# A complete raw-Bass cross-attention and binarised-FFN layer: eight batches pipelined over five engines, split float32r matmuls, and a checked fast softmax with an exact fallback

A Trainium2 kernel in raw Bass, reviewed for correctness before it was run.

## The reference

~~~python
import numpy as np
import jax
import jax.numpy as jnp
def _softmax(x, axis=-1):
    return jax.nn.softmax(x, axis=axis)
def _gelu(x):
    return jax.nn.gelu(x, approximate=True)
def _silu(x):
    return jax.nn.silu(x)
def _sigmoid(x):
    return jax.nn.sigmoid(x)
def _layernorm(x, axis=-1, eps=1e-05):
    m = jnp.mean(x, axis=axis, keepdims=True)
    v = jnp.var(x, axis=axis, keepdims=True)
    return (x - m) / jnp.sqrt(v + eps)
def _scatter_add(tgt, idx, src, axis=0):
    return tgt.at[idx].add(src)
def _segment_sum(src, seg, n):
    return jax.ops.segment_sum(src, seg, n)
kernel_name = 'mk_xattn_ffn_d1_seqx_r4_ad1975'
def setup_inputs(seed: int=0):
    np.random.seed(seed)
    _w = jnp.asarray
    def _rec_inputs():
        import jax
        import jax.numpy as jnp
        _rk = jax.random.key(seed)
        x = -0.0003929 + 0.9999 * jax.random.normal(jax.random.fold_in(_rk, 1), (8, 512, 256), jnp.float32)
        _lenS = 512 - jax.random.randint(jax.random.fold_in(_rk, 7), (8,), 0, max(1, 512 // 4) + 1, jnp.int32)
        _lenS2 = 1024 - jax.random.randint(jax.random.fold_in(_rk, 8), (8,), 0, max(1, 1024 // 4) + 1, jnp.int32)
        _ctx_1024P = jax.random.normal(jax.random.fold_in(_rk, 11), (8, 16, 256), jnp.float32)
        _ctx_1024c = jax.random.dirichlet(jax.random.fold_in(_rk, 511), 0.3 * jnp.ones((16,), jnp.float32), (8, 1024))
        _ctx_1024t = jnp.einsum('bsk,bkd->bsd', _ctx_1024c, _ctx_1024P)
        _ctx_1024t = _ctx_1024t * jax.lax.rsqrt(jnp.mean(jnp.square(_ctx_1024t)) + 1e-12) * 0.953939
        ctx_1024 = 0.00208318 + 0.999174 * (_ctx_1024t + 0.3 * jax.random.normal(jax.random.fold_in(_rk, 611), (8, 1024, 256), jnp.float32))
        _validS = jnp.arange(512)[None, :] < _lenS[:, None]
        _validS2 = jnp.arange(1024)[None, :] < _lenS2[:, None]
        _causal = jnp.tril(jnp.ones((512, 512), dtype=bool))
        mask_BxSxS2_ff0 = jnp.where(jnp.ones((8, 512, 1024), dtype=bool), 0.0, -1000000000.0).astype(jnp.float32)
        return (x, ctx_1024, mask_BxSxS2_ff0)
    x, ctx_1024, mask_BxSxS2_ff0 = _rec_inputs()
    def _L0_xattn_setup():
        import jax, jax.numpy as jnp
        import numpy as np
        NUM_HEADS = 16
        DIM = 256
        key = jax.random.key(seed)
        ks = jax.random.split(key, 12)
        B, N, T, C = (4, 1024, 77, DIM)
        s = 1.0 / np.sqrt(C)
        return {'hidden_states': jax.random.normal(ks[0], (B, N, C), jnp.float32), 'encoder_hidden_states': jax.random.normal(ks[1], (B, T, C), jnp.float32), 'attention_mask': jnp.zeros((B, N, T), jnp.float32), 'Wq': jax.random.normal(ks[2], (C, C), jnp.float32) * s, 'bq': jnp.zeros((C,), jnp.float32), 'Wk': jax.random.normal(ks[3], (C, C), jnp.float32) * s, 'bk': jnp.zeros((C,), jnp.float32), 'Wv': jax.random.normal(ks[4], (C, C), jnp.float32) * s, 'bv': jnp.zeros((C,), jnp.float32), 'Wo': jax.random.normal(ks[5], (C, C), jnp.float32) * s, 'bo': jnp.zeros((C,), jnp.float32)}
    _L0_xattn_all = _L0_xattn_setup()
    _L0_xattn_in = {k: v for k, v in _L0_xattn_all.items() if k in ('Wq', 'bq', 'Wk', 'bk', 'Wv', 'bv', 'Wo', 'bo')}
    del _L0_xattn_all
    def _L0_ffn_setup():
        import jax, jax.numpy as jnp
        import numpy as np
        def _binarize(w):
            alpha = jax.lax.stop_gradient(jnp.mean(jnp.abs(w), axis=1, keepdims=True))
            bw = alpha * jnp.sign(w)
            return w + jax.lax.stop_gradient(bw - w)
        key = jax.random.key(seed)
        k1, k2, k3, k4, k5 = jax.random.split(key, 5)
        D, H = (256, 1024)
        x = jax.random.normal(k1, (64, 196, D), dtype=jnp.float32)
        w1 = jax.random.normal(k2, (H, D), dtype=jnp.float32) * 0.02
        b1 = jax.random.normal(k3, (H,), dtype=jnp.float32) * 0.02
        w2 = jax.random.normal(k4, (D, H), dtype=jnp.float32) * 0.02
        b2 = jax.random.normal(k5, (D,), dtype=jnp.float32) * 0.02
        return {'x': x, 'w1': w1, 'b1': b1, 'w2': w2, 'b2': b2}
    _L0_ffn_all = _L0_ffn_setup()
    _L0_ffn_in = {k: v for k, v in _L0_ffn_all.items() if k in ('w1', 'b1', 'w2', 'b2')}
    del _L0_ffn_all
    return {'x': x, 'ctx_1024': ctx_1024, 'mask_BxSxS2_ff0': mask_BxSxS2_ff0, 'L0_xattn_Wq': _L0_xattn_in['Wq'], 'L0_xattn_bq': _L0_xattn_in['bq'], 'L0_xattn_Wk': _L0_xattn_in['Wk'], 'L0_xattn_bk': _L0_xattn_in['bk'], 'L0_xattn_Wv': _L0_xattn_in['Wv'], 'L0_xattn_bv': _L0_xattn_in['bv'], 'L0_xattn_Wo': _L0_xattn_in['Wo'], 'L0_xattn_bo': _L0_xattn_in['bo'], 'L0_ffn_w1': _L0_ffn_in['w1'], 'L0_ffn_b1': _L0_ffn_in['b1'], 'L0_ffn_w2': _L0_ffn_in['w2'], 'L0_ffn_b2': _L0_ffn_in['b2']}
def reference(x, ctx_1024, mask_BxSxS2_ff0, L0_xattn_Wq, L0_xattn_bq, L0_xattn_Wk, L0_xattn_bk, L0_xattn_Wv, L0_xattn_bv, L0_xattn_Wo, L0_xattn_bo, L0_ffn_w1, L0_ffn_b1, L0_ffn_w2, L0_ffn_b2):
    import jax
    import jax.numpy as jnp
    def _L0_xattn_ref(hidden_states, encoder_hidden_states, attention_mask, Wq, bq, Wk, bk, Wv, bv, Wo, bo):
        import jax, jax.numpy as jnp
        import numpy as np
        NUM_HEADS = 16
        DIM = 256
        B, N, C = hidden_states.shape
        T = encoder_hidden_states.shape[1]
        H = NUM_HEADS
        D = C // H
        q = (hidden_states @ Wq.T + bq).reshape(B, N, H, D).transpose(0, 2, 1, 3)
        k = (encoder_hidden_states @ Wk.T + bk).reshape(B, T, H, D).transpose(0, 2, 1, 3)
        v = (encoder_hidden_states @ Wv.T + bv).reshape(B, T, H, D).transpose(0, 2, 1, 3)
        scale = 1.0 / jnp.sqrt(jnp.asarray(D, q.dtype))
        scores = jnp.einsum('bhnd,bhtd->bhnt', q, k) * scale + attention_mask[:, None, :, :]
        attn = jax.nn.softmax(scores, axis=-1)
        out = jnp.einsum('bhnt,bhtd->bhnd', attn, v)
        out = out.transpose(0, 2, 1, 3).reshape(B, N, C)
        return out @ Wo.T + bo
    def _L0_ffn_ref(x, w1, b1, w2, b2):
        import jax, jax.numpy as jnp
        import numpy as np
        def _binarize(w):
            alpha = jax.lax.stop_gradient(jnp.mean(jnp.abs(w), axis=1, keepdims=True))
            bw = alpha * jnp.sign(w)
            return w + jax.lax.stop_gradient(bw - w)
        bw1 = _binarize(w1)
        h = jnp.einsum('bsd,hd->bsh', x, bw1) + b1
        h = jax.nn.gelu(h, approximate=False)
        bw2 = _binarize(w2)
        out = jnp.einsum('bsh,dh->bsd', h, bw2) + b2
        return out
    x = x + _L0_xattn_ref(_layernorm(x, axis=-1), ctx_1024, mask_BxSxS2_ff0, L0_xattn_Wq, L0_xattn_bq, L0_xattn_Wk, L0_xattn_bk, L0_xattn_Wv, L0_xattn_bv, L0_xattn_Wo, L0_xattn_bo)
    x = x + _L0_ffn_ref(_layernorm(x, axis=-1), L0_ffn_w1, L0_ffn_b1, L0_ffn_w2, L0_ffn_b2)
    return x
_drawn_inputs = setup_inputs
def setup_inputs(seed=0):
    import zlib
    import numpy as np
    out = dict(_drawn_inputs(seed))
    spreads = {'L0_xattn_bq': (0.0, 0.401),
     'L0_xattn_bk': (0.0, 0.8),
     'L0_xattn_bv': (0.0, 0.1),
     'L0_xattn_bo': (0.0, 0.1)}
    factors = {'L0_ffn_b1': 8.0, 'L0_ffn_b2': 3.356}
    for name, (base, spread) in spreads.items():
        noise = np.random.default_rng([zlib.crc32(name.encode()), seed]).standard_normal(out[name].shape)
        drawn = base * np.exp(spread * noise) if base else spread * noise
        out[name] = jnp.asarray(drawn.astype(out[name].dtype))
    for name, factor in factors.items():
        out[name] = (out[name] * factor).astype(out[name].dtype)
    return out
~~~

## The kernel

A first version; none has passed the check yet.

The kernel runs layernorm, 16-head cross-attention, residual, layernorm and the sign-weight FFN for all eight batches in one program, with semaphores written by hand. Projections and the probability-value product stay in fp32. Scores and FFN matmuls use float32r with each data operand split into a high and a low part. The fast path omits the mask and the row maximum, and counts nonzero mask entries, out-of-range sums and non-finite results. If any count is off, a flag sends every engine through an exact masked softmax that recomputes the output.

~~~python
import numpy as np
import concourse.bass as bass
from concourse import mybir
from contextlib import ExitStack
F32 = mybir.dt.float32
F32R = mybir.dt.float32r
I32 = mybir.dt.int32
ALU = mybir.AluOpType
ACT = mybir.ActivationFunctionType
AX = mybir.AxisListType
P = 128
NB, S, T, D = 8, 512, 1024, 256
NH, DH, HID = 16, 16, 1024
CT = D // P
ST = S // P
KC = T // P
HC = HID // P
NG = 4
GH = NH // NG
NPAIR = NH // 2
SCALE = 0.25
EPS = 1e-5
SUM_LO, SUM_HI = 2.0 ** -30, 2.0 ** 30
A_USES = 6
B_USES = 2 * NG * KC
X_USES = 2 * NH * ST
M_READY, M_FREE = 12, 6
T_READY, T_FREE = 5, 3
STACK = 16 * 16
def layer(nc, x, ctx_t, mask, wq_t, wk_t, wv_t, wo_t, bq, bk, bv_row, bo_row, w1, w1_t, w2_t, b1, b2_row,
          ident_in, halves_in, out):
    es = ExitStack()
    with es:
        def sb(name, shape, dt=F32):
            return es.enter_context(nc.sbuf_tensor(name, shape, dt))
        def sem(name):
            return es.enter_context(nc.semaphore(name))
        ident = sb("ident", [P, P])
        halves = sb("halves", [P, 2])
        zero = sb("zero", [P, 1])
        mean_w = sb("mean_w", [P, P])
        wq, wk, wv, wo = (sb(n, [P, CT, D]) for n in ("wq", "wk", "wv", "wo"))
        w1_sign = sb("w1_sign", [P, CT, HID], F32R)
        w2_sign = sb("w2_sign", [P, HC, D], F32R)
        bq_s, bk_s = sb("bq_s", [P, CT]), sb("bk_s", [P, CT])
        b1_s, alpha1 = sb("b1_s", [P, HC]), sb("alpha1", [P, HC])
        bv_s, bo_s, b2_s, alpha2 = (sb(n, [P, D]) for n in ("bv_s", "bo_s", "b2_s", "alpha2"))
        stage = sb("stage", [P, ST, T])
        w1t_raw = stage[:, 0:2, :]
        w2t_raw = stage[:, 2:4, :]
        ctx_s = sb("ctx_s", [P, CT, T])
        xn = sb("xn", [P, ST, D])
        xnT = sb("xnT", [P, CT, S])
        q_split = sb("q_split", [P, 2, CT, S])
        k_split = sb("k_split", [P, 2, CT, T])
        probsT = k_split[:].rearrange("p a t (b n) -> p (a t b) n", n=S)
        q_stack = sb("q_stack", [P, NPAIR, S], F32R)
        k_stack = sb("k_stack", [P, NPAIR, T], F32R)
        v_aug = sb("v_aug", [P, KC, 2, NH // 2, 32])
        probs = sb("probs", [P, 4, T])
        attn_e, attn_o = sb("attn_e", [P, S]), sb("attn_o", [P, S])
        sums, rsum, attn_u = sb("sums", [P, S]), sb("rsum", [P, S]), sb("attn_u", [P, S])
        attnT = sb("attnT", [P, CT, S])
        y = sb("y", [P, ST, D])
        xn2 = sb("xn2", [P, ST, D])
        xh, xl = sb("xh", [P, CT, S], F32R), sb("xl", [P, CT, S], F32R)
        hf = sb("hf", [P, 2, S])
        hh, hl = sb("hh", [P, 2, S], F32R), sb("hl", [P, 2, S], F32R)
        bn, mv = sb("bn", [P, ST, 6]), sb("mv", [P, ST, 2])
        var, rstd, minus_half = sb("var", [P, ST]), sb("rstd", [P, ST]), sb("minus_half", [P, ST])
        row_max = sb("row_max", [P, 1])
        found = sb("found", [P, NB, 8])
        small = sb("small", [P, 5])
        bad, bad2, bad_all, dve_idle, pool_idle = (small[:, k:k + 1] for k in range(5))
        flag = sb("flag", [P, 1], I32)
        slot = [es.enter_context(nc.psum_tensor(f"slot{i}", [P, 2 * S], F32)) for i in range(2)]
        acc = [es.enter_context(nc.psum_tensor(f"acc{i}", [P, S], F32)) for i in range(2)]
        bank = [es.enter_context(nc.psum_tensor(f"bank{i}", [P, S], F32)) for i in range(2)]
        x0_loaded, w_loaded, wv_loaded = sem("x0_loaded"), sem("w_loaded"), sem("wv_loaded")
        const_loaded, ffn_loaded = sem("const_loaded"), sem("ffn_loaded")
        x_loaded, ctx_loaded, res_loaded = sem("x_loaded"), sem("ctx_loaded"), sem("res_loaded")
        mask_loaded, mask_used = sem("mask_loaded"), sem("mask_used")
        mean_w_set, exponent_set, abs_ready, signs_ready = sem("mean_w_set"), sem("exponent_set"), sem("abs_ready"), sem("signs_ready")
        var_ready, rstd_ready = sem("var_ready"), sem("rstd_ready")
        xn_ready, xn2_ready = sem("xn_ready"), sem("xn2_ready")
        stack_ready = [sem(f"stack_ready{p}") for p in range(NPAIR)]
        slot_ready, slot_free = sem("slot_ready"), [sem("slot0_free"), sem("slot1_free")]
        acc_ready, acc_free = sem("acc_ready"), [sem("acc0_free"), sem("acc1_free")]
        bank_ready, bank_free = sem("bank_ready"), [sem("bank0_free"), sem("bank1_free")]
        attn_ready, h_split, out_ready, out_stored = sem("attn_ready"), sem("h_split"), sem("out_ready"), sem("out_stored")
        pool_ticks = sem("pool_ticks")
        max_ready, exact_probs = sem("max_ready"), sem("exact_probs")
        dve_done, bad_ready, bad_summed, flag_ready = sem("dve_done"), sem("bad_ready"), sem("bad_summed"), sem("flag_ready")
        block = es.enter_context(nc.Block())
        @block.sync
        def _(sp):
            sp.dma_start(wq[:], wq_t).then_inc(w_loaded, 16)
            sp.dma_start(wk[:], wk_t).then_inc(w_loaded, 16)
            sp.dma_start(wv[:], wv_t).then_inc(wv_loaded, 16)
            sp.dma_start(bv_s[:], bv_row).then_inc(wv_loaded, 16)
            sp.dma_start(stage[:, 2:4, :].rearrange("p a n -> p (a n)"), w2_t).then_inc(ffn_loaded, 16)
            sp.dma_start(probs[:, 2:4, :].rearrange("p a n -> p (a n)"), w1).then_inc(ffn_loaded, 16)
            sp.dma_start(stage[:, 0:2, :], w1_t).then_inc(ffn_loaded, 16)
            sp.dma_start(b1_s[:], b1).then_inc(ffn_loaded, 16)
            sp.dma_start(wo[:], wo_t).then_inc(ffn_loaded, 16)
            sp.dma_start(bo_s[:], bo_row).then_inc(ffn_loaded, 16)
            sp.dma_start(b2_s[:], b2_row).then_inc(ffn_loaded, 16)
            def build_stacks(freed):
                sp.wait_ge(slot_free[0], freed + 2)
                sp.wait_ge(slot_free[1], freed + 2)
                for p in range(NPAIR):
                    for a in range(2):
                        t, row = divmod((2 * p + a) * DH, P)
                        for r in range(4):
                            to = slice(64 * a + 16 * r, 64 * a + 16 * r + DH)
                            sp.dma_start(q_stack[to, p, :].bitcast(F32),
                                         q_split[row:row + DH, r // 2, t, :]).then_inc(stack_ready[p], 16)
                            sp.dma_start(k_stack[to, p, :].bitcast(F32),
                                         k_split[row:row + DH, r % 2, t, :]).then_inc(stack_ready[p], 16)
            build_stacks(0)
            with sp.Fori(0, NB - 1) as n:
                build_stacks((A_USES + B_USES) // 2 * n + (A_USES + B_USES) // 2)
            sp.wait_ge(flag_ready, 1)
            with sp.If(sp.value_load(flag[0:1, 0:1]) != 0):
                with sp.Fori(0, NB) as i:
                    build_stacks((A_USES + X_USES) // 2 * i + (A_USES + B_USES) // 2 * NB)
        @block.gpsimd
        def _(pool):
            pool.dma_start(xn[:], x[0].rearrange("(m p) c -> p m c", p=P)).then_inc(x_loaded, 16)
            pool.dma_start(ident[:], ident_in).then_inc(x0_loaded, 16)
            pool.dma_start(ctx_s[:], ctx_t[0].rearrange("(t p) n -> p t n", p=P)).then_inc(ctx_loaded, 16)
            pool.dma_start(bq_s[:], bq).then_inc(const_loaded, 16)
            pool.dma_start(bk_s[:], bk).then_inc(const_loaded, 16)
            pool.dma_start(halves[:], halves_in).then_inc(const_loaded, 16)
            nc.gpsimd.memset(minus_half[:], -0.5).then_inc(exponent_set, 1)
            pool.wait_ge(exponent_set, 1)
            def hold(semaphore, value, ticks):
                if not (isinstance(ticks, int) and ticks == 0):
                    pool.wait_ge(pool_ticks, ticks)
                pool.wait_ge(semaphore, value)
                nc.gpsimd.tensor_tensor(pool_idle, minus_half[:, 0:1], minus_half[:, 0:1], ALU.mult
                                        ).then_inc(pool_ticks, 1)
            def power(k):
                pool.wait_ge(var_ready, k)
                nc.gpsimd.tensor_tensor(rstd[:], var[:], minus_half[:], ALU.pow).then_inc(rstd_ready, 1)
            def store(b, n, ticks):
                hold(out_ready, 2 * n + 2, ticks)
                pool.dma_start(out[b].rearrange("(m p) c -> p m c", p=P), xn2[:]).then_inc(out_stored, 16)
                hold(out_stored, 16 * n + 16, ticks + 1)
            def mask_part(b, n, part):
                pool.dma_start(stage[:, 0:2, :],
                               mask[b, part * 2 * P:(part + 1) * 2 * P, :].rearrange("(m p) k -> p m k", p=P)
                               ).then_inc(mask_loaded, 16)
            def batch(n, last):
                pool.dma_start(y[:], x[n].rearrange("(m p) c -> p m c", p=P)).then_inc(res_loaded, 16)
                if not last:
                    hold(slot_ready, (A_USES + B_USES) * n + A_USES, 4 * n + 1)
                    pool.dma_start(xn[:], x[n + 1].rearrange("(m p) c -> p m c", p=P)).then_inc(x_loaded, 16)
                    pool.dma_start(ctx_s[:], ctx_t[n + 1].rearrange("(t p) n -> p t n", p=P)).then_inc(ctx_loaded, 16)
                mask_part(n, n, 0)
                hold(mask_used, 2 * n + 1, 4 * n + (1 if last else 2))
                mask_part(n, n, 1)
                if not last:
                    power(2 * n + 2)
                    power(2 * n + 3)
                else:
                    power(2 * n + 2)
                store(n, n, 4 * n + (2 if last else 3))
            hold(exponent_set, 1, 0)
            power(1)
            pool.wait_ge(signs_ready, 1)
            with pool.Fori(0, NB - 1) as n:
                batch(n, False)
            batch(NB - 1, True)
            pool.wait_ge(flag_ready, 1)
            with pool.If(pool.value_load(flag[0:1, 0:1]) != 0):
                with pool.Fori(0, NB) as i:
                    pool.dma_start(xn[:], x[i].rearrange("(m p) c -> p m c", p=P)).then_inc(x_loaded, 16)
                    pool.dma_start(ctx_s[:], ctx_t[i].rearrange("(t p) n -> p t n", p=P)).then_inc(ctx_loaded, 16)
                    pool.dma_start(y[:], x[i].rearrange("(m p) c -> p m c", p=P)).then_inc(res_loaded, 16)
                    pool.dma_start(stage[:], mask[i].rearrange("(m p) k -> p m k", p=P)).then_inc(mask_loaded, 16)
                    power(2 * i + 2 * NB + 1)
                    power(2 * i + 2 * NB + 2)
                    store(i, i + NB, 2 * i + 4 * NB)
        @block.tensor
        def _(pe):
            def stage_a(n, used, freed, first=False):
                pe.wait_ge(xn_ready, n + 1)
                if not first:
                    pe.wait_ge(slot_free[0], freed)
                for c in range(CT):
                    for m in range(ST):
                        last = nc.tensor.transpose(slot[0][:, c * S + m * P:c * S + (m + 1) * P],
                                                   xn[:, m, c * P:(c + 1) * P], ident[:])
                last.then_inc(slot_ready, 1)
                if first:
                    pe.wait_ge(w_loaded, 32)
                else:
                    pe.wait_ge(slot_free[1], freed)
                pe.wait_ge(slot_free[0], freed + 1)
                for t in range(CT):
                    for c in range(CT):
                        last = nc.tensor.matmul(slot[1][:, t * S:(t + 1) * S], wq[:, c, t * P:(t + 1) * P],
                                                xnT[:, c, :], start=(c == 0), stop=(c == CT - 1))
                last.then_inc(slot_ready, 1)
                pe.wait_ge(ctx_loaded, 16 * n + 16)
                for t in range(CT):
                    if t == 1:
                        pe.wait_ge(slot_free[1], freed + 1)
                    for half in range(2):
                        for c in range(CT):
                            last = nc.tensor.matmul(slot[t][:, half * S:(half + 1) * S], wk[:, c, t * P:(t + 1) * P],
                                                    ctx_s[:, c, half * S:(half + 1) * S],
                                                    start=(c == 0), stop=(c == CT - 1))
                    last.then_inc(slot_ready, 1)
                if first:
                    pe.wait_ge(wv_loaded, 32)
                for v in range(2):
                    pe.wait_ge(slot_free[v], freed + 2)
                    for kk in range(KC // 2):
                        kc = v * (KC // 2) + kk
                        for c in range(CT):
                            last = nc.tensor.matmul(slot[v][:, kk * D:(kk + 1) * D], ctx_s[:, c, kc * P:(kc + 1) * P],
                                                    wv[:, c, :], start=(c == 0), stop=(c == CT - 1))
                    last.then_inc(slot_ready, 1)
            def values(n, j):
                g, kc = divmod(j, KC)
                if kc == 0:
                    pe.wait_ge(acc_free[g % 2], T_FREE * n + g // 2 + 1)
                for h in range(GH):
                    e = 2 * j + h // 2
                    last = nc.tensor.matmul(acc[g % 2][32 * h:32 * h + 32, :], v_aug[:, kc, g % 2, (g // 2) * GH + h, :],
                                            probs[:, e % 4, (h % 2) * S:(h % 2 + 1) * S],
                                            start=(kc == 0), stop=(kc == KC - 1))
                if kc == KC - 1:
                    last.then_inc(acc_ready, 1)
            def stage_b(n, freed):
                for j in range(NG * KC):
                    g, kc = divmod(j, KC)
                    for i in range(2):
                        p = 2 * g + i
                        if kc == 0:
                            pe.wait_ge(stack_ready[p], STACK * n + STACK)
                        pe.wait_ge(slot_free[i], freed + j)
                        for a in range(2):
                            last = nc.tensor.matmul(slot[i][:, a * S:(a + 1) * S],
                                                    k_stack[64 * a:64 * a + 64, p, kc * P:(kc + 1) * P],
                                                    q_stack[64 * a:64 * a + 64, p, :], start=True, stop=True)
                        last.then_inc(slot_ready, 1)
                    if j:
                        values(n, j - 1)
                for i in range(2):
                    pe.wait_ge(slot_free[i], freed + NG * KC)
                values(n, NG * KC - 1)
            def exact_b(n, i, freed):
                for hd in range(NH):
                    g, h = divmod(hd, GH)
                    p, a = divmod(hd, 2)
                    if a == 0:
                        pe.wait_ge(stack_ready[p], STACK * n + STACK)
                    for qi in range(ST):
                        k = hd * ST + qi
                        pe.wait_ge(slot_free[0], freed + k)
                        for half in range(2):
                            last = nc.tensor.matmul(slot[0][:, half * S:(half + 1) * S],
                                                    q_stack[64 * a:64 * a + 64, p, qi * P:(qi + 1) * P],
                                                    k_stack[64 * a:64 * a + 64, p, half * S:(half + 1) * S],
                                                    start=True, stop=True)
                        last.then_inc(slot_ready, 1)
                        pe.wait_ge(exact_probs, NH * ST * i + k + 1)
                        pe.wait_ge(slot_free[1], freed + k)
                        for kc in range(KC):
                            last = nc.tensor.transpose(slot[1][:, kc * P:(kc + 1) * P],
                                                       probs[:, 1, kc * P:(kc + 1) * P], ident[:])
                        last.then_inc(slot_ready, 1)
                    pe.wait_ge(slot_free[1], freed + (hd + 1) * ST)
                    if h == 0:
                        pe.wait_ge(acc_free[g % 2], T_FREE * n + g // 2 + 1)
                    for kc in range(KC):
                        last = nc.tensor.matmul(acc[g % 2][32 * h:32 * h + 32, :], v_aug[:, kc, g % 2, (g // 2) * GH + h, :],
                                                probsT[:, kc, :], start=(kc == 0), stop=(kc == KC - 1))
                    if h == GH - 1:
                        last.then_inc(acc_ready, 1)
            def stage_o(n):
                pe.wait_ge(attn_ready, 2 * n + 2)
                for m in range(ST):
                    if m % 2 == 0:
                        pe.wait_ge(bank_free[m // 2], M_FREE * n + 1)
                    for c in range(CT):
                        last = nc.tensor.matmul(bank[m // 2][:, (m % 2) * D:(m % 2 + 1) * D],
                                                attnT[:, c, m * P:(m + 1) * P], wo[:, c, :],
                                                start=(c == 0), stop=(c == CT - 1))
                    if m % 2:
                        last.then_inc(bank_ready, 1)
            def stage_f(n):
                pe.wait_ge(xn2_ready, n + 1)
                for c in range(CT):
                    pe.wait_ge(bank_free[c], M_FREE * n + 2)
                    for m in range(ST):
                        last = nc.tensor.transpose(bank[c][:, m * P:(m + 1) * P], xn2[:, m, c * P:(c + 1) * P], ident[:])
                    last.then_inc(bank_ready, 1)
                for c in range(CT):
                    pe.wait_ge(bank_free[c], M_FREE * n + 3)
                def up(m):
                    if m >= 2:
                        pe.wait_ge(bank_free[m % 2], M_FREE * n + 3 + m // 2)
                    k = 0
                    for part in (xh, xl):
                        for c in range(CT):
                            last = nc.tensor.matmul(bank[m % 2][:], w1_sign[:, c, m * P:(m + 1) * P], part[:, c, :],
                                                    start=(k == 0), stop=(k == 2 * CT - 1))
                            k += 1
                    last.then_inc(bank_ready, 1)
                up(0)
                up(1)
                for a in range(2):
                    pe.wait_ge(acc_free[a], T_FREE * n + 3)
                for m in range(HC):
                    pe.wait_ge(h_split, HC * n + m + 1)
                    for tok in range(ST):
                        for part in (hh, hl):
                            first = m == 0 and tok % 2 == 0 and part is hh
                            done = m == HC - 1 and tok % 2 == 1 and part is hl
                            last = nc.tensor.matmul(acc[tok // 2][:, (tok % 2) * D:(tok % 2 + 1) * D],
                                                    part[:, m % 2, tok * P:(tok + 1) * P], w2_sign[:, m, :],
                                                    start=first, stop=done, skip_group_check=True)
                    if m == HC - 1:
                        last.then_inc(acc_ready, 1)
                    if m + 2 < HC:
                        up(m + 2)
            pe.wait_ge(x0_loaded, 16)
            stage_a(0, 0, 0, first=True)
            pe.wait_ge(mean_w_set, 1)
            pe.wait_ge(abs_ready, 1)
            for half in range(2):
                for m in range(HC):
                    last = nc.tensor.matmul(bank[half][:, 0:P], mean_w[:],
                                            probs[:, 0:2, :].rearrange("p a (b d) -> p (a b) d", d=D)[:, m, half * P:(half + 1) * P],
                                            start=(m == 0), stop=(m == HC - 1))
                last.then_inc(bank_ready, 1)
            pe.wait_ge(signs_ready, 1)
            per = A_USES + B_USES
            with pe.Fori(0, NB - 1) as n:
                stage_b(n, per // 2 * n + A_USES // 2)
                stage_o(n)
                stage_a(n + 1, per * n + per, per // 2 * n + per // 2)
                stage_f(n)
            stage_b(NB - 1, per // 2 * (NB - 1) + A_USES // 2)
            stage_o(NB - 1)
            stage_f(NB - 1)
            pe.wait_ge(bad_ready, 1)
            nc.tensor.matmul(bank[0][:, 0:1], mean_w[:], bad, start=True, stop=True).then_inc(bad_summed, 1)
            pe.wait_ge(flag_ready, 1)
            with pe.If(pe.value_load(flag[0:1, 0:1]) != 0):
                per_x = A_USES + X_USES
                with pe.Fori(0, NB) as i:
                    stage_a(i + NB, per_x * i + per * NB, per_x // 2 * i + per // 2 * NB)
                    exact_b(i + NB, i, per_x // 2 * i + (per // 2 * NB + A_USES // 2))
                    stage_o(i + NB)
                    stage_f(i + NB)
        @block.scalar
        def _(act):
            def stage_a(used):
                act.wait_ge(slot_ready, used + 1)
                nc.scalar.copy(xnT[:].rearrange("p c n -> p (c n)"), slot[0][:]).then_inc(slot_free[0], 1)
            def stage_b(used):
                for e in range(B_USES):
                    act.wait_ge(slot_ready, used + e + 1)
                    nc.scalar.activation(probs[:, e % 4, :], slot[e % 2][:], ACT.Exp, scale=SCALE
                                         ).then_inc(slot_free[e % 2], 1)
            def exact_b(i):
                for k in range(NH * ST):
                    act.wait_ge(max_ready, NH * ST * i + k + 1)
                    nc.scalar.activation(probs[:, 1, :], probs[:, 0, :], ACT.Exp, bias=row_max[:, 0:1]
                                         ).then_inc(exact_probs, 1)
            def stage_f(n):
                for m in range(HC):
                    act.wait_ge(bank_ready, M_READY * n + 2 + 5 + m)
                    if m >= 2:
                        act.wait_ge(h_split, HC * n + m - 1)
                    nc.scalar.activation(hf[:, m % 2, :], bank[m % 2][:], ACT.Gelu, bias=b1_s[:, m:m + 1],
                                         scale=alpha1[:, m:m + 1]).then_inc(bank_free[m % 2], 1)
            act.wait_ge(ffn_loaded, 16 * 7)
            nc.scalar.activation(probs[:, 0:2, :], w2t_raw, ACT.Abs).then_inc(abs_ready, 1)
            stage_a(0)
            act.wait_ge(signs_ready, 1)
            per = A_USES + B_USES
            with act.Fori(0, NB - 1) as n:
                stage_b(per * n + A_USES)
                stage_a(per * n + per)
                stage_f(n)
            stage_b(per * (NB - 1) + A_USES)
            stage_f(NB - 1)
            act.wait_ge(flag_ready, 1)
            with act.If(act.value_load(flag[0:1, 0:1]) != 0):
                with act.Fori(0, NB) as i:
                    stage_a((A_USES + X_USES) * i + per * NB)
                    exact_b(i)
                    stage_f(i + NB)
        @block.vector
        def _(dve):
            chain = [0, 0]
            def done(ins):
                ins.then_inc(dve_done, 1)
                chain[1] += 1
                return chain[0] + chain[1]
            def counted_loop(times, per_pass, body):
                start = chain[0] + chain[1]
                with dve.Fori(0, times) as i:
                    chain[0], chain[1] = per_pass * i + start, 0
                    body(i)
                    assert chain[1] == per_pass, chain[1]
                chain[0], chain[1] = start + times * per_pass, 0
            def statistics(src, k):
                for m in range(ST):
                    c = done(nc.vector.bn_stats(bn[:, m, :], src[:, m, :]))
                dve.wait_ge(dve_done, c)
                nc.vector.memset(dve_idle, 0.0)
                for m in range(ST):
                    c = done(nc.vector.bn_aggr(mv[:, m, :], bn[:, m, :]))
                dve.wait_ge(dve_done, c)
                nc.vector.tensor_scalar(var[:], mv[:, :, 1], EPS, None, ALU.add).then_inc(var_ready, 1)
                dve.wait_ge(rstd_ready, k)
            def layernorm(dst, src, k, ready):
                statistics(src, k)
                for m in range(ST):
                    last = nc.vector.tensor_scalar(dst[:, m, :], src[:, m, :], mv[:, m, 0:1], rstd[:, m:m + 1],
                                                   ALU.subtract, ALU.mult)
                last.then_inc(ready, 1)
            def norm_x(n, k):
                dve.wait_ge(x_loaded, 16 * n + 16)
                layernorm(xn, xn, k, xn_ready)
            def split(hi, lo, src, bias, signal):
                c = done(nc.vector.tensor_scalar(hi.bitcast(F32R), src, bias, None, ALU.add))
                dve.wait_ge(dve_done, c)
                last = nc.vector.scalar_tensor_tensor(lo.bitcast(F32R), src, bias, hi, ALU.add, ALU.subtract)
                if signal is None:
                    done(last)
                else:
                    last.then_inc(signal, 1)
            def stage_a(used):
                dve.wait_ge(slot_ready, used + 2)
                for t in range(CT):
                    split(q_split[:, 0, t, :], q_split[:, 1, t, :], slot[1][:, t * S:(t + 1) * S], bq_s[:, t:t + 1],
                          slot_free[1] if t == CT - 1 else None)
                for t in range(CT):
                    dve.wait_ge(slot_ready, used + 3 + t)
                    split(k_split[:, 0, t, :], k_split[:, 1, t, :], slot[t][:], bk_s[:, t:t + 1], slot_free[t])
                for v in range(2):
                    dve.wait_ge(slot_ready, used + 5 + v)
                    for e in range(2):
                        last = nc.vector.tensor_tensor(
                            v_aug[:, v * (KC // 2):(v + 1) * (KC // 2), e, :, 16 * e:16 * e + DH],
                            slot[v][:].rearrange("p (k e h d) -> p k e h d", e=2, h=NH // 2, d=DH)[:, :, e, :, :],
                            bv_s[:].rearrange("p (e h d) -> p e h d", e=2, d=DH)[:, e, :, :].unsqueeze(1)
                            .to_broadcast([P, KC // 2, NH // 2, DH]), ALU.add)
                    last.then_inc(slot_free[v], 1)
            def count_mask(n):
                for part in range(2):
                    dve.wait_ge(mask_loaded, 32 * n + 16 * (part + 1))
                    nc.vector.tensor_scalar(stage[:, 0:2, :], stage[:, 0:2, :], 0.0, None, ALU.not_equal, ALU.add,
                                            accum_out=found[:, n, part:part + 1]).then_inc(mask_used, 1)
            def residual(n):
                dve.wait_ge(res_loaded, 16 * n + 16)
                done(nc.vector.tensor_tensor(y[:], y[:], bo_s[:].unsqueeze(1).to_broadcast([P, ST, D]), ALU.add))
            def take_even(n, t):
                dve.wait_ge(acc_ready, T_READY * n + 2 * t + 1)
                nc.vector.tensor_copy(attn_e[:], acc[0][:]).then_inc(acc_free[0], 1)
            def take_odd(n, t, check):
                dve.wait_ge(acc_ready, T_READY * n + 2 * t + 2)
                nc.vector.tensor_copy(attn_o[:], acc[1][:]).then_inc(acc_free[1], 1)
                dve.wait_ge(acc_free[0], T_FREE * n + t + 2)
                c = done(nc.vector.tensor_scalar(sums[:], attn_e[:], halves[:, 1:2], None, ALU.mult))
                dve.wait_ge(dve_done, c)
                dve.wait_ge(acc_free[1], T_FREE * n + t + 2)
                c = done(nc.vector.scalar_tensor_tensor(sums[:], attn_o[:], halves[:, 0:1], sums[:], ALU.mult, ALU.add))
                dve.wait_ge(dve_done, c)
                if check is not None:
                    for k, (op, bound) in enumerate(((ALU.min, SUM_HI), (ALU.max, SUM_LO))):
                        c = done(nc.vector.scalar_tensor_tensor(rsum[:], sums[:], bound, sums[:], op, ALU.is_equal,
                                                                accum_out=found[:, check, 2 + 3 * t + k:3 + 3 * t + k]))
                        dve.wait_ge(dve_done, c)
                c = done(nc.vector.reciprocal(sums[:], sums[:]))
                c = done(nc.vector.tensor_scalar(attn_u[:], attn_e[:], halves[:, 0:1], None, ALU.mult))
                dve.wait_ge(dve_done, c)
                c = done(nc.vector.scalar_tensor_tensor(attn_u[:], attn_o[:], halves[:, 1:2], attn_u[:], ALU.mult, ALU.add))
                c = done(nc.vector.stream_shuffle(rsum[:], sums[:], list(range(16, 32)) + list(range(16))))
                dve.wait_ge(dve_done, c)
                if check is not None:
                    c = done(nc.vector.scalar_tensor_tensor(sums[:], attn_u[:], 0.0, zero[:].to_broadcast([P, S]), ALU.mult, ALU.is_equal,
                                                            accum_out=found[:, check, 4 + 3 * t:5 + 3 * t]))
                nc.vector.tensor_tensor(attnT[:, t, :], attn_u[:], rsum[:], ALU.mult).then_inc(attn_ready, 1)
            def stage_o(n, k):
                for a in range(2):
                    dve.wait_ge(bank_ready, M_READY * n + 2 + 1 + a)
                    yy = y[:, 2 * a:2 * a + 2, :].rearrange("p m c -> p (m c)")
                    nc.vector.tensor_tensor(yy, bank[a][:], yy, ALU.add).then_inc(bank_free[a], 1)
                for a in range(2):
                    dve.wait_ge(bank_free[a], M_FREE * n + 2)
                layernorm(xn2, y, k, xn2_ready)
                dve.wait_ge(xn2_ready, n + 1)
                c = done(nc.vector.tensor_tensor(y[:], y[:], b2_s[:].unsqueeze(1).to_broadcast([P, ST, D]), ALU.add))
                return c
            def stage_f(n, y_ready):
                for c in range(CT):
                    dve.wait_ge(bank_ready, M_READY * n + 2 + 3 + c)
                    d = done(nc.vector.tensor_copy(xh[:, c, :], bank[c][:]))
                    dve.wait_ge(dve_done, d)
                    nc.vector.tensor_tensor(xl[:, c, :], bank[c][:], xh[:, c, :].bitcast(F32), ALU.subtract
                                            ).then_inc(bank_free[c], 1)
                for m in range(HC):
                    dve.wait_ge(bank_free[m % 2], M_FREE * n + 4 + m // 2)
                    d = done(nc.vector.tensor_copy(hh[:, m % 2, :], hf[:, m % 2, :]))
                    dve.wait_ge(dve_done, d)
                    nc.vector.tensor_tensor(hl[:, m % 2, :], hf[:, m % 2, :], hh[:, m % 2, :].bitcast(F32), ALU.subtract
                                            ).then_inc(h_split, 1)
                dve.wait_ge(dve_done, y_ready)
                dve.wait_ge(acc_ready, T_READY * n + 5)
                for a in range(2):
                    to = xn2[:, 2 * a:2 * a + 2, :]
                    nc.vector.tensor_tensor(to, acc[a][:].rearrange("p (m c) -> p m c", c=D),
                                            alpha2[:].unsqueeze(1).to_broadcast([P, 2, D]), ALU.mult
                                            ).then_inc(acc_free[a], 1)
                    dve.wait_ge(acc_free[a], T_FREE * n + 4)
                    nc.vector.tensor_tensor(to, to, y[:, 2 * a:2 * a + 2, :], ALU.add).then_inc(out_ready, 1)
            nc.vector.memset(mean_w[:], 1.0 / HID).then_inc(mean_w_set, 1)
            done(nc.vector.memset(zero[:], 0.0))
            nc.vector.memset(v_aug[:, :, 0, :, 16:32], 1.0).then_inc(acc_free[0], 1)
            nc.vector.memset(v_aug[:, :, 1, :, 0:16], 1.0).then_inc(acc_free[1], 1)
            norm_x(0, 1)
            dve.wait_ge(const_loaded, 48)
            dve.wait_ge(wv_loaded, 32)
            stage_a(0)
            dve.wait_ge(ffn_loaded, 16 * 7)
            c = done(nc.vector.tensor_reduce(alpha1[:], probs[:, 2:4, :].rearrange("p a (b d) -> p (a b) d", d=D),
                                             AX.X, ALU.add, apply_absolute_value=True))
            dve.wait_ge(dve_done, c)
            done(nc.vector.tensor_scalar(alpha1[:], alpha1[:], 1.0 / D, None, ALU.mult))
            k_tmp = attnT[:].rearrange("p c n -> p (c n)")
            for raw, sign in ((w1t_raw.rearrange("p a n -> p (a n)"), w1_sign[:].rearrange("p a n -> p (a n)")),
                              (w2t_raw.rearrange("p a n -> p (a n)"), w2_sign[:].rearrange("p a n -> p (a n)"))):
                for half in range(2):
                    part = slice(half * T, (half + 1) * T)
                    c = done(nc.vector.tensor_scalar(k_tmp, raw[:, part], 0.0, None, ALU.is_lt))
                    dve.wait_ge(dve_done, c)
                    c = done(nc.vector.scalar_tensor_tensor(sign[:, part], raw[:, part], 0.0, k_tmp, ALU.is_gt, ALU.subtract))
                    dve.wait_ge(dve_done, c)
            for half in range(2):
                dve.wait_ge(bank_ready, half + 1)
                nc.vector.tensor_copy(alpha2[:, half * P:(half + 1) * P], bank[half][:, 0:P]).then_inc(bank_free[half], 1)
                dve.wait_ge(bank_free[half], 1)
            nc.vector.memset(row_max[:], 0.0).then_inc(signs_ready, 1)
            def fast_batch(n, last):
                residual(n)
                count_mask(n)
                if not last:
                    norm_x(n + 1, 2 * n + 2)
                for t in range(CT):
                    take_even(n, t)
                    take_odd(n, t, n)
                y_ready = stage_o(n, 2 * n + (2 if last else 3))
                if not last:
                    stage_a((A_USES + B_USES) * n + (A_USES + B_USES))
                stage_f(n, y_ready)
            counted_loop(NB - 1, FAST_DONE, lambda n: fast_batch(n, False))
            fast_batch(NB - 1, True)
            mask_found = found[:, :, 0:2]
            good_found = found[:, :, 2:8]
            c = done(nc.vector.tensor_reduce(bad, mask_found, AX.XY, ALU.add))
            c = done(nc.vector.tensor_reduce(bad2, good_found, AX.XY, ALU.add))
            dve.wait_ge(dve_done, c)
            c = done(nc.vector.tensor_scalar(bad2, bad2, -1.0, float(NB * 6 * S), ALU.mult, ALU.add))
            dve.wait_ge(dve_done, c)
            nc.vector.tensor_tensor(bad, bad, bad2, ALU.add).then_inc(bad_ready, 1)
            dve.wait_ge(bad_summed, 1)
            c = done(nc.vector.tensor_scalar(bad_all, bank[0][:, 0:1], 0.0, FORCE, ALU.not_equal, ALU.max))
            dve.wait_ge(dve_done, c)
            nc.vector.tensor_copy(flag[:], bad_all).then_inc(flag_ready, 1)
            dve.wait_ge(flag_ready, 1)
            def exact_batch(i):
                n = i + NB
                norm_x(n, 2 * i + 2 * NB + 1)
                stage_a((A_USES + X_USES) * i + (A_USES + B_USES) * NB)
                residual(n)
                dve.wait_ge(mask_loaded, 16 * i + 32 * NB + 16)
                for p in range(NPAIR):
                    dve.wait_ge(stack_ready[p], STACK * n + STACK)
                used = (A_USES + X_USES) * i + ((A_USES + B_USES) * NB + A_USES)
                for hd in range(NH):
                    for qi in range(ST):
                        k = hd * ST + qi
                        dve.wait_ge(slot_ready, used + 2 * k + 1)
                        nc.vector.scalar_tensor_tensor(probs[:, 0, :], slot[0][:], SCALE, stage[:, qi, :],
                                                       ALU.mult, ALU.add).then_inc(slot_free[0], 1)
                        dve.wait_ge(slot_free[0], (A_USES + X_USES) // 2 * i
                                    + ((A_USES + B_USES) // 2 * NB + A_USES // 2 + k + 1))
                        nc.vector.tensor_reduce(row_max[:], probs[:, 0, :], AX.X, ALU.max, negate=True
                                                ).then_inc(max_ready, 1)
                        dve.wait_ge(slot_ready, used + 2 * k + 2)
                        nc.vector.tensor_copy(probsT[:, :, qi * P:(qi + 1) * P],
                                              slot[1][:].rearrange("p (k q) -> p k q", q=P)).then_inc(slot_free[1], 1)
                    g, h = divmod(hd, GH)
                    if h == GH - 1:
                        if g % 2 == 0:
                            take_even(n, g // 2)
                        else:
                            take_odd(n, g // 2, None)
                y_ready = stage_o(n, 2 * i + 2 * NB + 2)
                stage_f(n, y_ready)
            with dve.If(dve.value_load(flag[0:1, 0:1]) != 0):
                counted_loop(NB, EXACT_DONE, exact_batch)
FAST_DONE, EXACT_DONE = 51, 45
FORCE = 0.0
def _rows(w):
    return np.ascontiguousarray(w.reshape(-1, P, w.shape[1]).transpose(1, 0, 2))
def kernel(**inputs):
    import concourse.bacc as _bacc
    from concourse.bass_utils import run_bass_kernel_spmd as _run
    a = {k: np.asarray(v) for k, v in inputs.items()}
    f = lambda name: a["L0_" + name]
    tile, col, par, ch = np.meshgrid(np.arange(2), np.arange(4), np.arange(2), np.arange(DH), indexing="ij")
    attn_order = (DH * (GH * (2 * tile + par) + col) + ch).reshape(-1)
    par, half, col, ch = np.meshgrid(np.arange(2), np.arange(2), np.arange(4), np.arange(DH), indexing="ij")
    v_order = (DH * (GH * (2 * half + par) + col) + ch).reshape(-1)
    row = lambda v: np.ascontiguousarray(np.broadcast_to(v[None, :], (P, v.shape[0])))
    col_ = lambda v: np.ascontiguousarray(v.reshape(-1, P).T)
    w1, w2 = f("ffn_w1"), f("ffn_w2")
    lane = np.arange(P) % 32 < 16
    arrays = {
        "x": a["x"], "ctx_t": np.ascontiguousarray(a["ctx_1024"].transpose(0, 2, 1)), "mask": a["mask_BxSxS2_ff0"],
        "wq_t": _rows(f("xattn_Wq").T), "wk_t": _rows(f("xattn_Wk").T), "wv_t": _rows(f("xattn_Wv").T[:, v_order]),
        "wo_t": _rows(f("xattn_Wo").T[attn_order]), "bq": col_(f("xattn_bq")), "bk": col_(f("xattn_bk")),
        "bv_row": row(f("xattn_bv")[v_order]), "bo_row": row(f("xattn_bo")),
        "w1": _rows(w1).reshape(P, -1), "w1_t": _rows(w1.T), "w2_t": _rows(w2.T).reshape(P, -1),
        "b1": col_(f("ffn_b1")), "b2_row": row(f("ffn_b2")),
        "ident": np.eye(P, dtype=np.float32), "halves": np.stack([lane, ~lane], 1).astype(np.float32),
    }
    nc = _bacc.Bacc("TRN2", target_bir_lowering=False, num_devices=1)
    args = [nc.dram_tensor("in_" + n, v.shape, F32, kind="ExternalInput").ap() for n, v in arrays.items()]
    out = nc.dram_tensor("out", (NB, S, D), F32, kind="ExternalOutput").ap()
    layer(nc, *args, out)
    r = _run(nc, [{"in_" + n: v for n, v in arrays.items()}], core_ids=[0])
    return r.results[0]["out"]
~~~

## The check

The check is the build for the chip, then a run in the instruction-level simulator with its race detector on. The run must end, and the outputs must be finite and agree with the reference within bounds. The ways it can end:

A. it passes
B. a data race: two accesses to the same memory (SBUF, PSUM or DRAM) that nothing orders, a PSUM bank conflict among them
C. a semaphore race: a wait that different increments can meet, or an increment or clear that is not ordered with a wait and can change what the wait sees
D. deadlock or hang: instructions wait on each other for ever, whether the build finds the cycle, the simulator stops, or the run times out
E. NaN or inf turns up in an output or on the way
F. wrong values: finite, but they differ from the reference by more than the check allows
G. a read of memory that was never written or still holds another tile's data, or an access out of bounds
H. the build refuses the kernel: no space, an operand or instruction that the hardware rules do not allow, or a check of the builder such as low-precision accumulation
I. the chip stops the program with an error

## The review, before the run

**Score slots.** `slot_free[i]` rises 3 times in stage A and 32 in stage B, so 35 per batch, matching `per // 2`. Scores for step j wait for `freed + j` with freed = 35n+3, which also proves that `v_aug` is written. `values(n, j-1)` follows both waits of step j, so its probabilities exist. ACT overwrites `probs[:, e % 4, :]` only after score use e. PE issues that score after `values(j-2)`, the last reader. Safe.

**Accumulators.** `acc_ready` gains 5 per batch. `acc_free` gains 3 per bank after the initial memset increment. The four heads in `acc[g % 2]` occupy different quadrants, so their start flags do not clear one another. The down projection interleaves two column groups per bank and starts only the first; the second finds its bits clear and overwrites. This is the idiom in the Trainium skill's "PSUM — Partial Sum Buffer" page. Safe.

**FFN banks.** `bank_ready` is 2 initially plus 12 per batch. `bank_free` is 1 plus 6 per bank: one residual, one split and four Gelu reads. `up(m)` is issued after down m-2, so Gelu m, and hence the `hh` and `hl` rewrite, cannot overtake PE. `hf` is held by `act.wait_ge(h_split, HC * n + m - 1)`. Safe.

**Stacks.** Each `stack_ready[p]` receives 16 DMAs of 16, or 256 per batch, and PE waits for the full total. SP rebuilds only after `slot_free` reaches 35n+37, which follows every stage B read. On the fast path, DVE rewrites the split tensors only after PE has consumed all eight stack counts. The two row tiles of a score write different banks. Safe.

**DMA reuse.** `xn` and `ctx_s` reload after `slot_ready` 70n+6, the last stage A matmul. `y` and `xn2` are protected by `store`, because the power that releases the next `xn2` write follows the out-stored hold in Pool order. Mask part 1 waits for `mask_used`. The next part 0 relies on `out_ready` and DVE in-order completion. Safe on that assumption.

**Counts.** FAST_DONE is 1+8+18+9+5+10 = 51 and EXACT_DONE is 8+5+1+12+9+10 = 45, so the assertion holds. Pool ticks advance 4 per looped batch and 3 in the last, ending at 32 = 4·NB. Powers run 1 to 16 in the order in which DVE asks.

**Same-engine reads after writes.** `split`, `statistics`, `take_odd` and `stage_f` wait on the producer. The reduction of `found` relies on later cumulative waits.

**Deadlock.** PE runs B, O, A(n+1), F; ACT and DVE follow the same order. Pool issues the mask and x loads before the powers, as DVE consumes them. No cycle found.

**Layout and numerics.** `v_order`, `attn_order` and the half-swapping shuffle agree: row 32h+16e+ch is head 4(2t+e)+h. Good counts are 8·6·512 = 24576, exact in fp32. The input mask is zero, so the flag should be 0. Alpha, sign and Gelu scaling follow the reference. `v_aug`, both stacks and `found` are fully written before they are read.

**Space.** Large SBUF tensors total 211968 bytes per partition and the small ones 552, or 768 if each is padded to 32. About 208 KiB is usable. It fits by a thin margin. PSUM uses all eight banks exactly.

**Least trust.** The float32r stack path: `q_stack[to, p, :].bitcast(F32)` is filled by a plain copy and then read by a float32r matmul. The DMA skill page says a float32r destination always counts as a cast, which only GpSimd can do, so the bitcast is right for the SP queue. The values were rounded when `split` wrote them. A build check on the matmul operand's producer, or the thin SBUF margin, could still object.

A 61%, B 9%, C 3%, D 4%, E 2%, F 5%, G 2%, H 13%, I 1%

Forecast: A

## The result

The version passed the check.

## Why

Only one result is shown, a pass. The explanation below rests on reading the code. Every slip described is not run.

**Score slots and probabilities.** PE writes a score slot after `pe.wait_ge(slot_free[i], freed + j)` with freed = 35n+3, so step j starts only when j exponentials per slot are done. Both waits of step j come before `values(n, j - 1)`, so its probabilities are complete. ACT rewrites `probs[:, e % 4, :]` for step j only after that step's scores, which PE issues after `values(n, j-2)`, the last reader of those entries. A rotation of two entries would let ACT overwrite probabilities that PE had still to read.

**Semaphores raised by two engines.** `slot_free[0]` is raised by both ACT and DVE, and so is each `bank_free`. The increments cannot swap, because PE issues the work for the next one only after the previous wait. In stage A, the first rise of `slot_free[0]` is the `xnT` copy. The K projection that DVE will free comes after `pe.wait_ge(slot_free[0], freed + 1)`. Dropping that wait would let PE read `xnT` before the copy finished.

**DMA semaphores.** Each `stack_ready[p]` gets 16 transfers of 16 per batch, and `pe.wait_ge(stack_ready[p], STACK * n + STACK)` asks for the full 256. SP starts the next set only after `slot_free` reaches 35n+37, past all score reads of batch n. A wait for a partial total could be met by any subset of the transfers. The x, residual, mask and output semaphores each have one transfer in flight.

**Output buffer.** `xn2` serves as normalised input, FFN output and DMA source. `hold(out_stored, 16 * n + 16, ticks + 1)` precedes the next batch's `power` calls in Pool order, and DVE waits on `rstd_ready` before it rewrites `xn2`. With that hold, the store of batch n cannot race with the normalisation of batch n+1.

**FFN accumulation.** Two interleaved column groups share each `acc` bank, and `first = m == 0 and tok % 2 == 0 and part is hh` starts only the first. The second finds its written-bits clear and overwrites. A start on both would clear the first group's bits, and its next matmul would overwrite a partial sum.

**Numerics.** Scores use all four high/low products on 64 rows. The FFN weights are signs, so only the activations are split. The head orders in `v_order`, `attn_order` and the shuffle agree. Estimated from the inputs, scaled scores have a standard deviation near 1.4, so typical row sums lie in the thousands, far inside 2^-30 to 2^30.

**Space and build.** SBUF use comes to 212520 bytes per partition against about 212992, and PSUM uses all eight banks. The builder accepted this, and it accepted the float32r stacks filled through `.bitcast(F32)`. One more 512-byte tensor would exceed the counted space.

**Not settled.** The result does not say which path ran. With a zero mask and those sums the flag should be 0, so the exact branch was built but probably not executed. If so, the pass shows nothing about its waits or values. The error margin is not printed. Next part 0 of the mask relies on in-order completion on DVE, since Pool waits for `2 * n + 1` and then for `out_ready`; the race detector raised no objection.

## On a chip

The pass does not show whether the chip's float32r rounding and Gelu table give the same errors, since nothing shown measures either for this kernel, and the exact branch was probably not executed at all. The Trainium skill's "VectorE: DVE Perf Modes" page also warns that a high rate of completion increments from one engine can deadlock another on trn2; this code increments semaphores on very many instructions, and no chip run is shown.

## The review in hindsight

The forecast was right. What decided it was putting numbers on the two-sided counters: 35 per slot and batch, 12 and 6 for the banks, 5 and 3 for the accumulators, 256 per stack. Tying each reuse of `probs`, `hh` and `xn2` to a PE or Pool program-order step was the main argument against the race letters; the mask reuse still rested on an assumption.

There are two real gaps. The sentence "The input mask is zero, so the flag should be 0" covers only half of the flag, which also needs every row sum inside the two bounds and every result finite. The review counted the good entries but did not estimate the sums; a short variance estimate from the weights and biases would have done so.

The exact branch was checked by its totals, 45 and the Pool ticks, while the slot handshakes in `exact_b` were not walked. The review also did not say that a pass would probably leave that branch unexecuted.

The 13% on H was a fair doubt. The thin SBUF margin and the float32r producer rule could not be settled from the code alone, and the build accepted both.

## What to carry to other kernels

When two engines raise one semaphore, check that a third party's program order fixes which increment comes next, and count the rises per loop trip against the factor in each wait. For DMA semaphores, ask for the full total of one generation and gate the next generation behind the last reader. When two matmul groups on disjoint columns share a PSUM bank and a 32-partition quadrant and interleave, only the first matmul issued there may carry the start flag; groups in different quadrants, such as the four heads in `values`, may each carry one. Treat a fallback branch that the test inputs do not reach as unproven by a pass.
